# A change to a kernel

A Trainium2 kernel in raw Bass. Each change is traced through the code before it is run; then its result is given, and at the end why.

## The inputs

From the reference program:

~~~python
kernel_name = 'mk_gnn_resnorm_d4_gnn_r64_c579d6'
~~~

The reference program's inputs, by name, type and shape:

~~~text
x: float32 [100000, 64]
src: int32 [25000]
dst: int32 [25000]
edge_attr_2: float32 [25000, 2]
L0_gnn_proj_cosim: float32 [64, 64]
L0_gnn_W_ffn: float32 [64, 64]
L0_gnn_b_ffn: float32 [64]
L1_gnn_W_fc: float32 [64, 64]
L1_gnn_W_attn: float32 [1, 386]
L1_gnn_W_edge: float32 [2, 2]
L1_gnn_W_e2n: float32 [64, 2]
L1_gnn_W_m1: float32 [64, 64]
L1_gnn_W_m2: float32 [64, 64]
L2_gnn_W: float32 [64, 256]
L2_gnn_att_src: float32 [1, 4, 64]
L2_gnn_att_dst: float32 [1, 4, 64]
L2_gnn_bias: float32 [64]
L3_gnn_W1: float32 [128, 64]
L3_gnn_b1: float32 [64]
L3_gnn_W2: float32 [64, 64]
L3_gnn_b2: float32 [64]
~~~

## The kernel

This version passes the check below. Parts that the changes do not touch are left out, as marked.

~~~python
import numpy as np
from contextlib import ExitStack
from functools import partial
import concourse.bass as bass
from concourse import mybir
N, D, E = 100000, 64, 25000
SE = 1024
NS = (E + SE - 1) // SE
EP = NS * SE
LASTC = E - (NS - 1) * SE
HW = 512
NG = N // SE
RC = EP // 128
HEADS = 4
# ... lines 15 to 17 left out
PARTS = 3
FAR = 1 << 20
F32, I32, U8, BF16 = mybir.dt.float32, mybir.dt.int32, mybir.dt.uint8, mybir.dt.bfloat16
A = mybir.AluOpType
ACT = mybir.ActivationFunctionType
AX = mybir.AxisListType.X
# ... lines 24 to 28 left out
def merge(*streams):
    at = [[next(g), i, g] for i, g in enumerate(streams)]
# ... lines 31 to 38 left out
    for _ in merge(*streams):
        pass
def pairs(eng, *makers):
    with eng.Fori(0, NS // 2) as i:
        side_by_side(*(m(2 * i + par, par, i + 1) for par in range(2) for m in makers))
    side_by_side(*(m(NS - 1, 0, NS // 2 + 1) for m in makers))
# ... lines 45 to 49 left out
        for d, stage in reversed(list(enumerate(stages))):
# ... lines 51 to 68 left out
        for d, stage in reversed(list(enumerate(nodes))):
# ... lines 70 to 75 left out
        for d, stage in owns:
# ... lines 77 to 89 left out
def of(S, par):
    return lambda name: S(f"{name}{par}")
def settle(eng, sem):
    eng.sem_inc(sem, 1)
# ... lines 94 to 97 left out
def build(nc, a, out):
    ctx = ExitStack()
    with ctx:
        def sb(name, shape, dt=F32):
            return ctx.enter_context(nc.sbuf_tensor(name, shape, dt))
        def dram(name, shape, dt=F32):
            return nc.dram_tensor(name, shape, dt, kind="Internal").ap()
        class Sems:
            def __init__(self, prefix):
                self.prefix, self.made = prefix, {}
            def __call__(self, name):
                if name not in self.made:
                    self.made[name] = nc.alloc_semaphore(name=self.prefix + name)
                return self.made[name]
            def done(self):
# ... lines 113 to 119 stand in the diff
        XD = sb("XD", [128, NS * HW])
        XS = sb("XS", [128, NS * HW])
        SAME = sb("SAME", [128, NS * HW], U8)
        MORE = sb("MORE", [128, NS * HW], U8)
        src_i = sb("src_i", [128, 8 * NS], I32)
# ... lines 125 to 129 left out
        GA = sb("GA", [128, 2, HW])
        GB = sb("GB", [128, 2, HW])
# ... lines 132 to 140 left out
        W = [[work[:, (par * NW + i) * HW:(par * NW + i + 1) * HW] for i in range(NW)] for par in range(2)]
# ... lines 142 to 145 left out
        stat = sb("stat", [128, 8, NS])
        red = sb("red", [128, 32])
# ... lines 148 to 154 left out
        wfc = sb("wfc", [128, 128])
        chain = sb("chain", [128, 128])
        wh = [sb(f"wh{h}", [128, 128]) for h in range(HEADS)]
        w1d = sb("w1d", [128, 128])
        w1s = sb("w1s", [128, 128])
# ... lines 160 to 166 stand in the diff
        SMALL = [small[:, par, :] for par in range(2)]
        P = [ctx.enter_context(nc.psum_tensor(f"P{i}", [128, HW], F32)) for i in range(8)]
        BN = [[P[4 * par][:, :], P[4 * par + 2][:, :], P[4 * par + 3][:, :]] for par in range(2)]
        bff, relub, bias2, b1, b2, eps_t, eps_2 = (vec[:, i:i + 1] for i in (0, 1, 2, 4, 5, 6, 7))
        SRC = [XN[:, :, :].rearrange("p a c -> p (a c)").bitcast(I32), src_wide[:, :]]
        spread = sb("spread", [PARTS * 2 * HEADS, (HEADS + 1) * 128], BF16)
        spread_g = lambda g: spread[:, g * 128:(g + 1) * 128]
# ... lines 174 to 180 stand in the diff
        row_neg = sb("row_neg", [128, RC])
        row_last = sb("row_last", [128, RC])
        ends = sb("ends", [128, 2 * HEADS])
        carry = cols[0:HEADS, 0, 0:512].bitcast(F32)
        carry_in = sb("carry_in", [128, HEADS])
        def gather_ends(pool, s):
            for buf, look in ((GA, src_i), (GB, dst_i)):
                for j in range(8):
                    pool.indirect_dma_start(buf[:, s % 2, j * D:(j + 1) * D], None, a["x"],
                                            bass.IndirectOffsetOnAxis(ap=look[:, s * 8 + j:s * 8 + j + 1], axis=0)
                                            ).then_inc(SA(f"gathered{s % 2}"), 16)
        S, SA = Sems("su_"), Sems("a_")
# ... lines 193 to 199 left out
        before, grow, rest = XS[:, 0:RC].bitcast(I32), XS[:, 256:256 + RC], XS[:, 512:512 + RC]
        with nc.Block() as block:
# ... lines 202 to 204 left out
            def _(sp):
                def ld(dst, src):
                    sp.dma_start(dst, src).then_inc(S("load"), 16)
# ... lines 208 to 211 left out
                for h in range(2):
                    lo, hi = h * 64, h * 64 + 64
# ... lines 214 to 232 left out
                sp.wait_ge(S("load"), loads[0])
                sp.sem_inc(S("loaded"), 1)
                sp.wait_ge(S("fill"), 1)
                sp.dma_start(table[0][EP:2 * EP, :].rearrange("(p c) f -> p (c f)", p=128), XD[:, :]).then_inc(S("init"), 16)
                sp.wait_ge(S("init"), 16)
            @block.gpsimd
            def _(pool):
                pool.iota(row_i[:, :].rearrange("p (s j) -> p s j", j=8), [[SE, NS], [1, 8]], base=0,
                          channel_multiplier=8).then_inc(S("iota"), 1)
                pool.memset(XD[:, :], 0.0).then_inc(S("fill"), 1)
                pool.wait_ge(S("index_ready"), 1)
                for s in range(2):
                    gather_ends(pool, s)
            @block.vector
            def _(dve):
                step = [0]
                def link(ins):
                    step[0] += 1
                    ins.then_inc(S("dve"), 1)
                    dve.wait_ge(S("dve"), step[0])
# ... lines 253 to 257 left out
                dve.nop().then_inc(S("blocks_zero"), 1)
# ... lines 259 to 265 left out
                dve.nop().then_inc(S("zero"), 1)
# ... lines 267 to 270 left out
                dve.nop().then_inc(S("index_ready"), 1)
# ... lines 272 to 299 left out
                for h in range(2):
                    lo, hi = h * 64, h * 64 + 64
                    cols = lambda base: two_l[lo:hi, base + h:base + h + 7:2]
                    link(dve.tensor_copy(cols(0), sml[lo:hi, 0:4]))
                    link(dve.tensor_copy(cols(32), sml[lo:hi, 4:8]))
                    link(dve.tensor_copy(cols(40), sml[lo:hi, 8:12]))
                link(dve.tensor_tensor(w1d[:, :], W1a, w1s[:, :], A.subtract))
                dve.nop().then_inc(S("folded"), 1)
                dve.wait_ge(S("pe"), 1)
                link(dve.tensor_copy(CW, P[0][:, 0:128]))
# ... lines 310 to 318 stand in the diff
                dve.wait_ge(S("pe"), 2)
                link(dve.tensor_copy(chain[:, :], P[4][:, 0:128]))
                link(dve.tensor_reduce(red[:, 0:1], bias_row[:, :], AX, A.add))
                link(dve.tensor_scalar(red[:, 1:2], red[:, 0:1], 1.0 / D, None, A.mult))
                link(dve.tensor_scalar(bias_row[:, :], bias_row[:, :], red[:, 1:2], None, A.subtract))
            @block.tensor
            def _(pe):
# ... lines 326 to 331 left out
                for k in range(2):
                    last = pe.matmul(P[3][:, 4 + 2 * k:6 + 2 * k], Wmn[:, k, :], Blk[:, 1 + k:5 + k:3], start=True, stop=True)
                last.then_inc(S("pe"), 1)
# ... lines 335 to 339 left out
            def _(act):
                act.wait_ge(S("blocks_zero"), 1)
                for lo in (0, 64):
                    for t, name in blocks:
                        act.dma_start(t[lo:lo + 64, lo:lo + 64], a[name]).then_inc(S("block_load"), 16)
                    for k in range(HEADS):
                        act.dma_start(wh[k][lo:lo + 64, lo:lo + 64], a["w2l"][:, k * D:(k + 1) * D]).then_inc(S("block_load"), 16)
                act.wait_ge(S("pet"), 1)
                act.activation(wk[0][:, 0:128], P[5][:, 0:128], ACT.Copy).then_inc(S("cwt"), 1)
        S.done()
        def at(t, s):
            return t[:, bass.ds(s * HW, HW)]
# ... lines 352 to 361 left out
        def transpose4(pe, dst, src):
            for q in range(4):
                ins = pe.transpose(dst[:, q * 128:(q + 1) * 128], src[:, q * 128:(q + 1) * 128], ident[:, :])
            return ins
        def seg_scan(dve, T, k, V, F, m, op0, op1):
            dve.tensor_tensor_scan(F[0:64, :], m[0:64, :], V[0:64, :], car[0:64, :], op0, op1).then_inc(T("scan0"), 1)
            dve.wait_ge(T("scan0"), k)
            dve.tensor_copy(car[64:128, :], F[0:64, HW - 1:HW]).then_inc(T("mid_carry"), 1)
# ... lines 370 to 372 left out
            dve.tensor_copy(car[0:64, :], F[64:128, HW - 1:HW]).then_inc(T("next_carry"), 1)
# ... lines 374 to 376 left out
        def norm_pe(pe, T, s, par, k, far=False):
# ... lines 378 to 383 left out
        def back_pe(pe, T, s, par, k):
            yield 0
            pe.wait_ge(T("emb"), k)
            pe.wait_ge(T("kept"), k)
            transpose4(pe, P[4 * par + 3], W[par][6]).then_inc(T("x_fm"), 1)
        def keeping(dve, S):
            for par in range(2):
                dve.sem_inc(S(f"kept{par}"), 1)
        def norm_act(act, T, s, par, k, far=False):
            yield 1
            act.wait_ge(T("centred"), k)
            act.activation(W[par][5], norm_bank(par, far)[:, :], ACT.Square).then_inc(T("square"), 1)
            yield 3
            act.wait_ge(T("variance"), k)
            act.activation(small[:, par, 8:16], small[:, par, 0:8], ACT.Sqrt, scale=1.0 / D, bias=eps_t).then_inc(T("deviation"), 1)
        def norm_dve(dve, T, s, par, k, free="stored", count=None, far=False):
            yield 2
            dve.wait_ge(T("square"), k)
            dve.tensor_reduce(small[:, par, 0:8], rows(W[par][5]), AX, A.add).then_inc(T("variance"), 1)
# ... lines 403 to 413 left out
            dve.scalar_tensor_tensor(at(XD, s), at(MORE, s), 0.0, P[4 * par + 3][:, ::-1], A.is_equal, A.mult).then_inc(T("kept"), 1)
        def store_table(sp, T, table_k, s, par, k, step=0):
# ... lines 416 to 424 left out
        BACK = [W[0][5], W[1][5]]
        def pass_back(dve, S, run=None):
# ... lines 427 to 430 left out
            def body(s, par, k, n):
# ... lines 432 to 434 left out
                for h in (1, 0):
                    lo, hi = 64 * h, 64 * h + 64
# ... lines 437 to 444 left out
            else:
                def stage(T, s, par, k):
                    yield 0
                    body(s, par, k, 2 * k - 1 + par)
# ... lines 449 to 454 left out
        def zero_carry(dve, S, value=0.0):
            dve.memset(car[:, :], value).then_inc(S("carry_start"), 1)
            dve.wait_ge(S("carry_start"), 1)
        def sm(par, k, n=1):
# ... lines 459 to 495 left out
        def node_pe0(pe, T, n, par, k):
# ... lines 497 to 500 left out
            pe.sem_inc(T("xn_free"), 1)
        def node_pe1(pe, T, n, par, k):
            yield from dense_pe(pe, T, par, k, 0)
        def node_act0(act, T, n, par, k):
            yield 4
            act.wait_ge(T("xt"), k)
            act.activation(W[par][0], BN[par][0], ACT.Identity, bias=relub).then_inc(T("vt"), 1)
# ... lines 508 to 513 left out
        def node_act3(act, T, n, par, k):
            yield 0
            act.wait_ge(T("y"), k)
            act.activation(W[par][4], W[par][2], ACT.Square).then_inc(T("sq2"), 1)
# ... lines 518 to 527 left out
        def node_dve3(dve, T, n, par, k):
            yield 1
            dve.wait_ge(T("sq2"), k)
            dve.tensor_reduce(sm(par, 4), rows(W[par][4]), AX, A.add).then_inc(T("ss2"), 1)
# ... lines 532 to 548 left out
        def nodes_sync(sp, S, base, *owns):
            def load(T, n, par, k):
# ... lines 551 to 556 left out
            for par in range(2):
                sp.sem_inc(S(f"out_stored{par}"), 16)
# ... lines 559 to 562 left out
        def nodes_tensor(pe, S, base, *owns):
            for par in range(2):
                pe.sem_inc(S(f"xn_free{par}"), 1)
            paced(pe, S, only(base, None, partial(node_pe0, pe), partial(node_pe1, pe)), owns)
        def nodes_scalar(act, S, base, *owns):
            paced(act, S, only(base, None, partial(node_act0, act), partial(node_act1, act), partial(node_act2, act), partial(node_act3, act)), owns)
        def nodes_vector(dve, S, base, *owns):
            paced(dve, S, only(base, None, None, None, partial(node_dve2, dve), partial(node_dve3, dve)), owns)
        def softmax_rows(block, S, logits, weights, K, slope, own):
            view = lambda i: work[:, i * 1024:i * 1024 + K * RC].rearrange("p (h c) -> p h c", h=K)
            L, T, R, X = (view(i) for i in range(4))
            LO, XO = (g[:, :, :].rearrange("p a c -> p (a c)")[:, 0:K * RC].rearrange("p (h c) -> p h c", h=K) for g in (GA, GB))
            half = [work[:, 4096 + i * 512:4096 + i * 512 + K * RC // 2].bitcast(BF16) for i in range(PARTS)]
            rest = work[:, 4096 + 6 * 512:4096 + 6 * 512 + K * RC]
# ... lines 577 to 586 stand in the diff
                        sp.dma_start(weights[part * K + h, :].rearrange("(p c) -> p c", p=128),
                                     half[part][:, h * RC:(h + 1) * RC]).then_inc(S("store"), 16)
                sp.wait_ge(S("store"), 16 * K * PARTS)
            rounds = [0]
            @block.vector
            def _(dve):
                step = [0]
                def link(ins):
                    step[0] += 1
                    ins.then_inc(S("dve"), 1)
                    dve.wait_ge(S("dve"), step[0])
                def scan(src, dst, mask, op0, op1, start, down=False):
# ... lines 599 to 607 left out
                    dve.nop().then_inc(S("ends"), 1)
                    dve.wait_ge(S("ends_row"), r)
                    link(dve.tensor_copy(carry[0:K, 0:256], P[0][0:K, 0:256]))
                    link(dve.memset(carry[0:K, 256:385], start))
                    into = carry[0:K, 256:384] if down else carry[0:K, 257:385]
                    link(dve.tensor_tensor_scan(d(into), d(carry[0:K, 128:256]), d(carry[0:K, 0:128]), start, op0, op1))
                    dve.nop().then_inc(S("carry"), 1)
                    dve.wait_ge(S("carry_in"), r)
                    link(dve.tensor_copy(carry_in[:, 0:K], P[1][:, 0:K]))
                    for h in range(K):
                        link(dve.tensor_tensor_scan(d(dst[:, h, :]), d(mask[:, :]), d(src[:, h, :]), carry_in[:, h:h + 1], op0, op1))
# ... lines 619 to 629 stand in the diff
                if own:
                    link(dve.scalar_tensor_tensor(LO, LO, slope, LO, A.mult, A.max))
                    link(dve.tensor_tensor(R, R, LO, A.max))
                    link(dve.tensor_tensor(LO, LO, R, A.subtract))
                link(dve.tensor_tensor(L, L, R, A.subtract))
                dve.nop().then_inc(S("shifted"), 1)
                dve.wait_ge(S("exp"), 1 + own)
# ... lines 637 to 648 left out
                dve.nop().then_inc(S("weights"), 1)
            @block.scalar
            def _(act):
                act.wait_ge(S("shifted"), 1)
                act.activation(X, L, ACT.Exp).then_inc(S("exp"), 1)
                if own:
                    act.activation(XO, LO, ACT.Exp).then_inc(S("exp"), 1)
            @block.tensor
            def _(pe):
                for r, down in enumerate((False, True, False, True)):
                    pe.wait_ge(S("ends"), r + 1)
                    pe.transpose(P[0][0:K, 0:128], ends[:, 0:K], ident[:, :])
                    pe.transpose(P[0][0:K, 128:256], ends[:, HEADS:HEADS + K], ident[:, :]).then_inc(S("ends_row"), 1)
                    pe.wait_ge(S("carry"), r + 1)
                    src = carry[0:K, 257:385] if down else carry[0:K, 256:384]
                    pe.transpose(P[1][:, 0:K], src, ident[0:K, 0:K]).then_inc(S("carry_in"), 1)
        with nc.Block() as block:
            @block.gpsimd
            def _(pool):
                for s in range(2, NS):
                    pool.wait_ge(SA(f"slot_free{s % 2}"), s // 2)
                    gather_ends(pool, s)
# ... lines 671 to 674 left out
            def _(pe):
                def edge(T, s, par, k):
# ... lines 677 to 682 left out
                    transpose4(pe, ends_bank(par, 1), GB[:, par, :]).then_inc(T("ends_fm"), 1)
# ... lines 684 to 688 left out
                    pe.sem_inc(T("slot_free"), 1)
# ... lines 690 to 708 left out
            def _(act):
                def edge(T, s, par, k):
                    bank = ends_bank(par, 0), ends_bank(par, 1)
                    hi, n_cols = (64, LASTC) if isinstance(s, int) and s == NS - 1 else (128, HW)
# ... lines 713 to 715 left out
                    act.activation(at(XD, s), bank[1], ACT.Copy).then_inc(T("ends"), 1)
                    act.activation(W[par][0], bank[0], ACT.Identity, bias=relub).then_inc(T("vt"), 1)
                    act.activation(W[par][1][0:hi, 0:n_cols], bank[0][0:hi, 0:n_cols], ACT.Square,
                                   accum_out=stat[0:hi, 0, bass.ds(s, 1)]).then_inc(T("sum_s"), 1)
                    act.wait_ge(T("sum_s"), k)
                    act.activation(W[par][1][0:hi, 0:n_cols], bank[1][0:hi, 0:n_cols], ACT.Square,
                                   accum_out=stat[0:hi, 1, bass.ds(s, 1)]).then_inc(T("sum_d"), 1)
# ... lines 723 to 796 left out
            def _(sp):
# ... lines 798 to 800 left out
                def load(T, s, par, k):
# ... lines 802 to 826 left out
        with nc.Block() as block:
# ... lines 828 to 830 left out
                def link(ins):
                    step[0] += 1
                    ins.then_inc(SB("dve"), 1)
                    dve.wait_ge(SB("dve"), step[0])
# ... lines 835 to 863 left out
            def _(pe):
                pe.wait_ge(SB("sums"), 1)
                pe.matmul(P[0][:, 0:2], ones[:, :], red[:, 0:2], start=True, stop=True).then_inc(SB("all"), 1)
            @block.scalar
            def _(act):
                act.wait_ge(SB("all"), 1)
                act.activation(red[:, 2:4], P[0][:, 0:2], ACT.Sqrt).then_inc(SB("norms"), 1)
        SB.done()
        S0 = Sems("c_")
        with nc.Block() as block:
            @block.gpsimd
            def _(pool):
                gather_rounds(pool, S0, look_i, table[0])
            @block.vector
            def _(dve):
                def gate(T, s, par, k):
                    yield 0
                    dve.tensor_tensor(W[par][0], at(XS, s), at(XD, s), A.mult).then_inc(T("product"), 1)
                    yield 4
                    dve.wait_ge(T("logit"), k)
                    dve.tensor_scalar(W[par][2], P[4 * par + 1][:, :], -5.0, 5.0, A.max, A.min).then_inc(T("clipped"), 1)
                def sums(T, s, par, k):
# ... lines 886 to 894 left out
                    dve.tensor_tensor(W[par][4], at(XD, s), W[par][3], A.add).then_inc(T("u"), 1)
# ... lines 896 to 898 left out
            def _(pe):
                for par in range(2):
                    pe.sem_inc(S0(f"slot_free{par}"), 1)
                def gate(T, s, par, k):
                    bank = P[4 * par + 1][:, :]
                    yield 1
                    pe.wait_ge(T("product"), k)
                    pe.matmul(bank, proj[:, :], W[par][0], start=True, stop=True).then_inc(T("cos"), 1)
                    yield 3
                    pe.wait_ge(T("relu"), k)
                    pe.matmul(bank, total[:, :], W[par][1], start=True, stop=True).then_inc(T("logit"), 1)
                def sums(T, s, par, k):
                    bank = P[4 * par][:, :]
                    yield 0
                    pe.wait_ge(T("gathered"), k * 128)
                    transpose4(pe, bank, GA[:, par, :]).then_inc(T("sums_fm"), 1)
                    pe.wait_ge(T("sums_fm"), k)
                    pe.sem_inc(T("slot_free"), 1)
                    yield 2
                    pe.wait_ge(T("scan1"), k)
                    pe.matmul(bank, wffn[:, :], W[par][7], start=True, stop=True).then_inc(T("ffn_mm"), 1)
                pipelined(pe, S0, gate, sums, partial(norm_pe, pe), partial(back_pe, pe))
            @block.scalar
            def _(act):
                def gate(T, s, par, k):
                    yield 2
                    act.wait_ge(T("cos"), k)
                    act.activation(W[par][1], P[4 * par + 1][:, :], ACT.Relu, scale=inv_scale).then_inc(T("relu"), 1)
# ... lines 927 to 929 left out
                def sums(T, s, par, k):
                    yield 3
                    act.wait_ge(T("ffn_mm"), k)
                    act.activation(W[par][3], P[4 * par][:, :], ACT.Relu, bias=bff).then_inc(T("ffn"), 1)
                pipelined(act, S0, gate, sums, partial(norm_act, act))
            @block.sync
            def _(sp):
                storing(sp, S0)
                pipelined(sp, S0, None, None, lambda T, s, par, k: store_table(sp, T, table[1], s, par, k, 6))
# ... lines 939 to 983 stand in the diff
                sp.dma_start(W[par][1][64 * h:64 * h + 2, :], a["attr"][:, bass.ds(s * SE + h * HW, HW)]).then_inc(T("eat"), 16)
        def load_weights(sp, T, w, par, s):
            for h in range(2):
                sp.dma_start(weight_rows[par][h:2 * w.shape[0]:2, :], w[:, bass.ds(s * SE + h * HW, HW)]).then_inc(T("weights"), 16)
        S2 = Sems("e_")
        with nc.Block() as block:
            @block.vector
            def _(dve):
                step = [0]
                def link(ins):
# ... lines 994 to 1024 stand in the diff
                link(dve.tensor_scalar(m, P[0][:, 4:8], 1.0 / E, None, A.mult))
                link(dve.scalar_tensor_tensor(red[:, 12:16], m, -1.0, m, A.mult, A.max))
                dve.nop().then_inc(S2("abs"), 1)
                link(dve.tensor_scalar(red[:, 16:20], m, 0.0, None, A.is_gt))
                link(dve.tensor_scalar(red[:, 20:24], m, 0.0, None, A.is_lt))
                link(dve.tensor_tensor(red[:, 16:20], red[:, 16:20], red[:, 20:24], A.subtract))
                dve.wait_ge(S2("root"), 1)
                link(dve.tensor_tensor(red[:, 16:20], red[:, 16:20], red[:, 24:28], A.mult))
                link(dve.tensor_tensor(red[:, 16:20], red[:, 16:20], grad[:, :], A.mult))
                link(dve.tensor_reduce(red[:, 28:29], red[:, 16:20], AX, A.add))
                dve.nop().then_inc(S2("weighted"), 1)
                dve.wait_ge(S2("shifted"), 1)
                link(dve.tensor_copy(shift, P[0][:, 8:9]))
            @block.gpsimd
            def _(pool):
                pool.memset(small[:, 0, 0:4:2], 0.5).then_inc(S2("exponents"), 1)
                pool.memset(small[:, 0, 1:4:2], 1.0 / 3.0).then_inc(S2("exponents"), 1)
                pool.wait_ge(S2("exponents"), 2)
                pool.wait_ge(S2("abs"), 1)
                pool.tensor_tensor(red[:, 24:28], red[:, 12:16], small[:, 0, 0:4], A.pow).then_inc(S2("root"), 1)
            @block.tensor
# ... lines 1046 to 1105 stand in the diff
            softmax_rows(block, SF, logit1_d, weight1_d, 1, 0.01, False)
        SF.done()
        S3 = Sems("g_")
        with nc.Block() as block:
            @block.sync
            def _(sp):
                storing(sp, S3)
                def load(T, s, par, k):
                    yield 0
                    sp.wait_ge(T("in_free"), k)
                    load_attributes(sp, T, s, par)
                    load_weights(sp, T, weight1_d, par, s)
                pipelined(sp, S3, load, None, None, lambda T, s, par, k: store_table(sp, T, table[2], s, par, k, 6))
                all_stored(sp, S3)
            @block.tensor
            def _(pe):
                pe.wait_ge(S3("start"), 1)
                def message(T, s, par, k):
                    yield 0
                    pe.matmul(P[4 * par][:, :], wfc[:, :], at(XS, s), start=True, stop=False)
                    pe.wait_ge(T("eat"), k * 32)
                    pe.wait_ge(T("weights"), k * 32)
                    pe.matmul(P[4 * par + 1][:, :], spread_all, weight_rows[par][0:2 * PARTS, :], start=True, stop=True).then_inc(T("weights_fm"), 1)
                    pe.matmul(P[4 * par][:, :], eprj[:, :], W[par][1], start=False, stop=True).then_inc(T("message"), 1)
                pipelined(pe, S3, None, message, None, partial(norm_pe, pe), partial(back_pe, pe))
            @block.vector
            def _(dve):
# ... lines 1133 to 1135 left out
                for par in range(2):
                    dve.sem_inc(S3(f"in_free{par}"), 1)
                dve.sem_inc(S3("start"), 1)
                zero_carry(dve, S3)
                def message(T, s, par, k):
# ... lines 1141 to 1145 left out
                    dve.sem_inc(T("in_free"), 1)
                def summed(T, s, par, k):
# ... lines 1148 to 1150 left out
                    dve.tensor_tensor(W[par][4], at(XD, s), F, A.add).then_inc(T("u"), 1)
# ... lines 1152 to 1154 left out
            def _(act):
                def message(T, s, par, k):
                    yield 1
                    act.wait_ge(T("weights_fm"), k)
                    act.activation(W[par][0], P[4 * par + 1][:, :], ACT.Copy).then_inc(T("weights_kept"), 1)
                pipelined(act, S3, None, message, None, partial(norm_act, act))
        S3.done()
        S4 = Sems("h_")
        with nc.Block() as block:
            @block.gpsimd
            def _(pool):
                gather_rounds(pool, S4, look_i, table[2])
            @block.vector
            def _(dve):
                pass_back(dve, S4, lambda stage: nodes_vector(dve, S4, NODES, (2, stage)))
            @block.tensor
            def _(pe):
                for par in range(2):
                    pe.sem_inc(S4(f"slot_free{par}"), 1)
                    pe.sem_inc(S4(f"read{par}"), 1)
                def states(T, s, par, k):
# ... lines 1176 to 1178 left out
                    transpose4(pe, P[4 * par + 1], GA[:, par, :]).then_inc(S4(f"fm{par}"), 1)
                    pe.wait_ge(S4(f"fm{par}"), k)
                    pe.sem_inc(S4(f"slot_free{par}"), 1)
                def logits(T, s, par, k):
                    yield 2
                    pe.wait_ge(S4(f"fm_kept{par}"), k)
                    pe.wait_ge(S4(f"back_free{par}"), k + 1)
                    pe.matmul(P[4 * par + 1][0:24, :], two_l[:, 0:24], at(XS, s), start=True, stop=False)
                    pe.matmul(P[4 * par + 1][0:24, :], two_l[:, 24:48], at(XD, (NS - 1) - s), start=False, stop=True).then_inc(S4(f"parts{par}"), 1)
                nodes_tensor(pe, S4, NODES, (2, states), (3, logits))
            @block.scalar
            def _(act):
                def states(T, s, par, k):
# ... lines 1192 to 1194 left out
                    act.wait_ge(S4(f"fm{par}"), k)
                    act.activation(at(XS, s), P[4 * par + 1][:, :], ACT.Copy).then_inc(S4(f"fm_kept{par}"), 1)
                def logits(T, s, par, k):
                    yield 3
                    act.wait_ge(S4(f"row_free{par}"), k)
                    act.wait_ge(S4(f"parts{par}"), k)
                    act.activation(W[par][7][0:24, :], P[4 * par + 1][0:24, :], ACT.Copy).then_inc(S4(f"read{par}"), 1)
                nodes_scalar(act, S4, NODES, (2, states), (3, logits))
            @block.sync
            def _(sp):
                for par in range(2):
                    sp.sem_inc(S4(f"row_free{par}"), 1)
                def logits(T, s, par, k):
                    yield 5
                    sp.wait_ge(S4(f"read{par}"), k + 1)
                    for h in range(2):
                        sp.dma_start(logit2_d[0:HEADS, bass.ds(s * SE + h * HW, HW)], W[par][7][h:8:2, :]).then_inc(S4(f"rows_stored{par}"), 16)
                        sp.dma_start(logit2_d[HEADS:3 * HEADS, bass.ds(((NS - 1) - s) * SE + h * HW, HW)], W[par][7][8 + h:24:2, :]).then_inc(S4(f"rows_stored{par}"), 16)
# ... lines 1213 to 1225 left out
        with nc.Block() as block:
            @block.sync
            def _(sp):
                storing(sp, S5)
                def load(T, s, par, k):
                    yield 0
                    sp.wait_ge(T("weights_free"), k)
                    load_weights(sp, T, weight2_d, par, s)
                pipelined(sp, S5, load, None, None, lambda T, s, par, k: store_table(sp, T, table[3], s, par, k, 6))
                all_stored(sp, S5)
# ... lines 1236 to 1284 left out
            def _(act):
                def kept(T, s, par, k):
                    base = HEADS * (k - 1)
                    for g in range(HEADS):
                        yield (1, 1, 4, 4)[g]
                        act.wait_ge(T("weights_fm"), base + g + 1)
                        if g >= 2:
                            act.wait_ge(T("scaled"), base + g - 1)
                        elif not (isinstance(k, int) and k < 2):
                            act.wait_ge(T("scaled"), base - 2 + g + 1)
                        act.activation(KEPT(par, g), WB(par, g), ACT.Copy).then_inc(T("weights_kept"), 1)
                pipelined(act, S5, None, kept, None, partial(norm_act, act, far=True))
# ... lines 1297 to 1300 left out
            def _(dve):
                pass_back(dve, S8)
            @block.scalar
            def _(act):
                supers(act, lambda s, par, k, n: keep_back(act, S8, s, par, n))
        S8.done()
        S6 = Sems("k_")
        with nc.Block() as block:
# ... lines 1309 to 1336 left out
            def _(dve):
                zero_carry(dve, S6, -BIG)
                def stream(T, s, par, k):
# ... lines 1340 to 1360 left out
            def _(pe):
                for par in range(2):
                    pe.sem_inc(S6(f"slot_free{par}"), 1)
                def stream(T, s, par, k):
                    bank = [P[4 * par + i][:, :] for i in range(2)]
# ... lines 1366 to 1382 left out
            def _(act):
                def stream(T, s, par, k):
                    yield 1
                    act.wait_ge(T("fm"), k)
                    act.activation(W[par][1], P[4 * par][:, :], ACT.Copy).then_inc(T("fm_kept"), 1)
                    yield 3
                    act.wait_ge(T("hidden_mm"), k)
                    act.activation(W[par][2], P[4 * par + 1][:, :], ACT.Relu, bias=b1).then_inc(T("hidden"), 1)
                pipelined(act, S6, stream, partial(norm_act, act))
def kernel(**inputs):
# ... lines 1393 to 1395 left out
    src, dst = x["src"], x["dst"]
# ... lines 1397 to 1405 left out
    row = np.arange(PARTS * 2 * HEADS)[:, None]
    to_half = row % 2 == np.arange(128)[None] // D
    spread = np.concatenate([to_half & (row // 2 % HEADS == g) for g in range(HEADS)] + [to_half], axis=1)
    attr = np.zeros((2, EP), np.float32)
# ... lines 1410 to 1430 left out
~~~

## The check

Each version is built for the chip and then run in the instruction-level simulator with its race detector on. The run must end, and the outputs must be finite and agree with the reference within bounds. A version can fail by a data race, a semaphore race, a deadlock, NaN or inf, wrong values, a read of memory that it has not written, or a refusal by the build. The simulator fills memory that was never written with NaN and refuses most reads of bytes that still belong to an earlier tile.

## Change 1, to the kernel above

~~~diff
--- before.py
+++ after.py
@@ -113,7 +113,7 @@
                 nc.clear_and_free_semaphores(list(self.made.values()))
                 nc.all_engine_barrier()
         table = [dram(f"table{k}", [2 * EP, D]) for k in range(4)]
-        logit1_d = dram("logit1_d", [EP])
+        logit1_d = dram("logit1_d", [2, EP])
         weight1_d = dram("weight1_d", [PARTS, EP], BF16)
         logit2_d = dram("logit2_d", [3 * HEADS, EP])
         weight2_d = dram("weight2_d", [PARTS * HEADS, EP], BF16)
@@ -160,7 +160,7 @@
         w2 = sb("w2", [128, 128])
         eprj = sb("eprj", [128, 128])
         keep = sb("keep", [128, 128])
-        one_l = sb("one_l", [128, 6])
+        one_l = sb("one_l", [128, 12])
         two_l = sb("two_l", [128, 48])
         vec = sb("vec", [128, 16])
         XNS = [XN[:, par, :] for par in range(2)]
@@ -174,7 +174,7 @@
         spread_all = spread[0:2 * PARTS, HEADS * 128:(HEADS + 1) * 128]
         weight_rows = [GA[0:PARTS * 2 * HEADS, par, 0:HW // 2].bitcast(BF16) for par in range(2)]
         bias_row = sb("bias_row", [128, D])
-        inv_scale, mu_s, mu_d, shift = (vec[:, i:i + 1] for i in range(8, 12))
+        inv_scale, about, shift = (vec[:, i:i + 1] for i in (8, 9, 11))
         grad = sb("grad", [128, 4])
         row_same = sb("row_same", [128, RC])
         row_more = sb("row_more", [128, RC])
@@ -310,9 +310,9 @@
                 for h in range(2):
                     lo, hi = h * 64, h * 64 + 64
                     for c in range(2):
-                        link(dve.tensor_copy(one_l[lo:hi, 2 * c + h:2 * c + h + 1], P[1][lo:hi, (0, 3)[c]:(0, 3)[c] + 1]))
+                        link(dve.tensor_copy(one_l[lo:hi, 6 * c + h:6 * c + h + 1], P[1][lo:hi, (0, 3)[c]:(0, 3)[c] + 1]))
                     link(dve.tensor_copy(eprj[lo:lo + 2, lo:hi], P[2][lo:lo + 2, 0:64]))
-                    link(dve.tensor_copy(one_l[lo:lo + 2, 4 + h:5 + h], P[2][lo:lo + 2, 64:65]))
+                    link(dve.tensor_copy(one_l[lo:lo + 2, 8 + h:9 + h], P[2][lo:lo + 2, 64:65]))
                 for k in range(2):
                     link(dve.tensor_copy(grad[:, k:k + 3:2], P[3][:, 4 + 2 * k:6 + 2 * k]))
                 dve.nop().then_inc(S("cw"), 1)
@@ -577,10 +577,9 @@
             all_ = lambda m: m[:, :].rearrange("p (o c) -> p o c", o=1).to_broadcast([128, K, RC])
             @block.sync
             def _(sp):
-                for t, lo in ((L, 0), (T, K), (LO, 2 * K)) if own else ((L, 0),):
+                for t, lo in ((L, 0), (T, K), (LO, 2 * K)) if own else ((L, 0), (T, K)):
                     for h in range(K):
-                        src = logits[lo + h, :] if own else logits
-                        sp.dma_start(t[:, h, :], src.rearrange("(p c) -> p c", p=128)).then_inc(S("load"), 16)
+                        sp.dma_start(t[:, h, :], logits[lo + h, :].rearrange("(p c) -> p c", p=128)).then_inc(S("load"), 16)
                 sp.wait_ge(S("weights"), 1)
                 for part in range(PARTS):
                     for h in range(K):
@@ -619,11 +618,11 @@
                 def spread(t, dst):
                     link(dve.tensor_tensor(t, t, all_(row_last), A.mult))
                     scan(t, dst, row_more, A.mult, A.add, 0.0, down=True)
-                dve.wait_ge(S("load"), 16 * K * (1 + 2 * own))
+                dve.wait_ge(S("load"), 16 * K * (2 + own))
                 if own:
                     link(dve.tensor_tensor(L, L, T, A.add))
                 else:
-                    link(dve.tensor_scalar(L, L, shift, None, A.add))
+                    link(dve.scalar_tensor_tensor(L, L, shift, T, A.add, A.add))
                 link(dve.scalar_tensor_tensor(L, L, slope, L, A.mult, A.max))
                 scan(L, T, row_neg, A.add, A.max, -BIG)
                 spread(T, R)
@@ -939,45 +938,119 @@
                 all_stored(sp, S0)
         S0.done()
         S1 = Sems("d_")
+        EAT = [GB[:, par, :] for par in range(2)]
+        ROW = [W[par][6] for par in range(2)]
+        own_bank = lambda par: P[4 * par + 1]
+        whole = lambda s, last: not (isinstance(s, int) and s == last)
         with nc.Block() as block:
             @block.gpsimd
             def _(pool):
                 gather_rounds(pool, S1, look_i, table[1])
             @block.vector
             def _(dve):
-                pass_back(dve, S1, lambda stage: nodes_vector(dve, S1, 0, (2, stage)))
+                for par in range(2):
+                    dve.memset(EAT[par], 0.0).then_inc(S1("eat0"), 1)
+                dve.wait_ge(S1("eat0"), 2)
+                for par in range(2):
+                    dve.sem_inc(S1(f"eat_free{par}"), 1)
+                def cube(side):
+                    def stage(T, s, par, k):
+                        if side == 0 and isinstance(s, int) and s == 0:
+                            yield -1
+                            dve.wait_ge(S1("first_mean"), 1)
+                            dve.tensor_scalar(about, own_bank(0)[:, 0:1], -1.0 / HW, None, A.mult).then_inc(S1("about"), 1)
+                        yield 4
+                        tile = (s, (NS - 1) - s)[side]
+                        n, c = (128, HW) if whole(s, (NS - 1, 0)[side]) else (64, LASTC)
+                        SQ = W[par][7 + side][0:n, 0:c]
+                        dve.wait_ge(S1(f"square{side}{par}"), k)
+                        dve.scalar_tensor_tensor(SQ, own_bank(par)[0:n, 0:c], about[0:n, :], SQ, A.add, A.mult,
+                                                 accum_out=stat[0:n, 5 + 2 * side, bass.ds(tile, 1)]).then_inc(S1(f"cube{side}{par}"), 1)
+                    return stage
+                pass_back(dve, S1, lambda stage: nodes_vector(dve, S1, 0, (2, stage), (3, cube(0)), (4, cube(1))))
             @block.tensor
             def _(pe):
                 for par in range(2):
                     pe.sem_inc(S1(f"slot_free{par}"), 1)
-                    pe.sem_inc(S1(f"fm_kept{par}"), 1)
                 def states(T, s, par, k):
                     yield 2
                     pe.wait_ge(S1(f"gathered{par}"), k * 128)
-                    pe.wait_ge(S1(f"fm_kept{par}"), k)
-                    transpose4(pe, P[4 * par + 1], GA[:, par, :]).then_inc(S1(f"fm{par}"), 1)
+                    if not (isinstance(k, int) and k == 1):
+                        pe.wait_ge(S1(f"row{par}"), k - 1)
+                    transpose4(pe, own_bank(par), GA[:, par, :]).then_inc(S1(f"fm{par}"), 1)
                     pe.wait_ge(S1(f"fm{par}"), k)
                     pe.sem_inc(S1(f"slot_free{par}"), 1)
-                nodes_tensor(pe, S1, 0, (2, states))
+                def src_z(T, s, par, k):
+                    yield 2
+                    pe.wait_ge(S1(f"fm_kept{par}"), k)
+                    if isinstance(s, int) and s == 0:
+                        pe.matmul(own_bank(0)[:, 0:1], wfc[:, :], stat[:, 2, 0:1], start=True, stop=True).then_inc(S1("first_mean"), 1)
+                        pe.wait_ge(S1("about"), 1)
+                    pe.matmul(own_bank(par)[:, :], wfc[:, :], at(XS, s), start=True, stop=True).then_inc(S1(f"z0{par}"), 1)
+                def dst_z(T, s, par, k):
+                    yield 3
+                    pe.wait_ge(S1(f"cube0{par}"), k)
+                    pe.wait_ge(S1(f"back_free{par}"), k + 1)
+                    pe.matmul(own_bank(par)[:, :], wfc[:, :], at(XD, (NS - 1) - s), start=True, stop=True).then_inc(S1(f"z1{par}"), 1)
+                def logits(T, s, par, k):
+                    yield 3
+                    pe.wait_ge(S1(f"cube1{par}"), k)
+                    pe.wait_ge(S1(f"eat{par}"), k * 32)
+                    pe.matmul(own_bank(par)[0:4, :], one_l[:, 0:4], at(XS, s), start=True, stop=False)
+                    pe.matmul(own_bank(par)[0:4, :], one_l[:, 4:8], at(XD, (NS - 1) - s), start=False, stop=False)
+                    pe.matmul(own_bank(par)[0:4, :], one_l[:, 8:12], EAT[par], start=False, stop=True).then_inc(S1(f"logit{par}"), 1)
+                    pe.wait_ge(S1(f"logit{par}"), k)
+                    pe.sem_inc(S1(f"eat_free{par}"), 1)
+                nodes_tensor(pe, S1, 0, (2, states), (3, src_z), (4, dst_z), (5, logits))
             @block.scalar
             def _(act):
+                def kept(out, src, n, c, column):
+                    if (n, c) == (128, HW):
+                        return act.activation(out, src, ACT.Copy, accum_out=column)
+                    act.activation(W[0][8 if src is BACK[0] else 7][0:n, 0:c], src[0:n, 0:c], ACT.Copy, accum_out=column)
+                    return act.activation(out, src, ACT.Copy)
                 def states(T, s, par, k):
                     yield 2
                     r_ = (NS - 1) - s
                     act.wait_ge(S1("back_carry0"), 2 * k - 1 + par)
-                    hi, c = (64, LASTC) if isinstance(s, int) and s == 0 else (128, HW)
-                    act.activation(W[par][8][0:hi, 0:c], BACK[par][0:hi, 0:c], ACT.Copy, accum_out=stat[0:hi, 3, bass.ds(r_, 1)])
-                    act.activation(at(XD, r_), BACK[par], ACT.Copy).then_inc(S1(f"back_free{par}"), 1)
+                    n, c = (128, HW) if whole(s, 0) else (64, LASTC)
+                    kept(at(XD, r_), BACK[par], n, c, stat[0:n, 3, bass.ds(r_, 1)]).then_inc(S1(f"back_free{par}"), 1)
                     yield 5
                     act.wait_ge(S1(f"fm{par}"), k)
-                    hi, c = (64, LASTC) if isinstance(s, int) and s == NS - 1 else (128, HW)
-                    bank = P[4 * par + 1]
-                    act.activation(W[par][7][0:hi, 0:c], bank[0:hi, 0:c], ACT.Copy, accum_out=stat[0:hi, 2, bass.ds(s, 1)])
-                    act.activation(at(XS, s), bank[:, :], ACT.Copy).then_inc(S1(f"fm_kept{par}"), 1)
-                nodes_scalar(act, S1, 0, (2, states))
+                    n, c = (128, HW) if whole(s, NS - 1) else (64, LASTC)
+                    kept(at(XS, s), own_bank(par)[:, :], n, c, stat[0:n, 2, bass.ds(s, 1)]).then_inc(S1(f"fm_kept{par}"), 1)
+                def square(side):
+                    def stage(T, s, par, k):
+                        yield 4
+                        tile = (s, (NS - 1) - s)[side]
+                        n, c = (128, HW) if whole(s, (NS - 1, 0)[side]) else (64, LASTC)
+                        act.wait_ge(S1(f"z{side}{par}"), k)
+                        act.activation(W[par][7 + side][0:n, 0:c], own_bank(par)[0:n, 0:c], ACT.Square, bias=about[0:n, :],
+                                       accum_out=stat[0:n, 4 + 2 * side, bass.ds(tile, 1)]).then_inc(S1(f"square{side}{par}"), 1)
+                    return stage
+                def logits(T, s, par, k):
+                    yield 6
+                    act.wait_ge(S1(f"logit{par}"), k)
+                    if not (isinstance(k, int) and k == 1):
+                        act.wait_ge(S1(f"row_stored{par}"), 32 * (k - 1))
+                    act.activation(ROW[par][0:4, :], own_bank(par)[0:4, :], ACT.Copy).then_inc(S1(f"row{par}"), 1)
+                nodes_scalar(act, S1, 0, (2, states), (3, square(0)), (4, square(1)), (5, logits))
             @block.sync
             def _(sp):
-                nodes_sync(sp, S1, 0)
+                def attributes(T, s, par, k):
+                    yield 1
+                    sp.wait_ge(S1(f"eat_free{par}"), k)
+                    for h in range(2):
+                        sp.dma_start(EAT[par][64 * h:64 * h + 2, :], a["attr"][:, bass.ds(s * SE + h * HW, HW)]).then_inc(S1(f"eat{par}"), 16)
+                def logits(T, s, par, k):
+                    yield 3
+                    sp.wait_ge(S1(f"row{par}"), k)
+                    for i, tile in enumerate((s, (NS - 1) - s)):
+                        sp.dma_start(logit1_d[i, bass.ds(tile * SE, SE)].rearrange("(a c) -> a c", a=2),
+                                     ROW[par][2 * i:2 * i + 2, :]).then_inc(S1(f"row_stored{par}"), 16)
+                nodes_sync(sp, S1, 0, (2, attributes), (6, logits))
+                for par in range(2):
+                    sp.wait_ge(S1(f"row_stored{par}"), 32 * (NS // 2 + 1 - par))
         S1.done()
         def load_attributes(sp, T, s, par):
             for h in range(2):
@@ -994,31 +1067,30 @@
                     step[0] += 1
                     ins.then_inc(S2("dve"), 1)
                     dve.wait_ge(S2("dve"), step[0])
-                for par in range(2):
-                    link(dve.memset(W[par][1], 0.0))
-                    dve.sem_inc(S2(f"eat_free{par}"), 1)
                 link(dve.tensor_reduce(red[:, 0:2], stat[:, 2:4, :], AX, A.add))
                 dve.nop().then_inc(S2("sums"), 1)
+                link(dve.tensor_reduce(red[:, 20:24], stat[:, 4:8, :], AX, A.add))
+                link(dve.memset(red[0:64, 30:31], float((NS - 1) * HW + LASTC)))
+                link(dve.memset(red[64:128, 30:31], float((NS - 1) * HW)))
                 dve.wait_ge(S2("folded"), 1)
                 link(dve.tensor_copy(red[:, 2:4], P[0][:, 0:2]))
                 dve.nop().then_inc(S2("means"), 1)
                 dve.wait_ge(S2("mu"), 1)
-                link(dve.tensor_scalar(vec[:, 9:11], P[1][:, 0:2], -1.0 / E, None, A.mult))
-                dve.nop().then_inc(S2("mu_ready"), 1)
-                def stream(s, par, k):
-                    T = of(S2, par)
-                    hi, c = (64, LASTC) if isinstance(s, int) else (128, HW)
-                    yield 2
-                    for side, mu in enumerate((mu_s, mu_d)):
-                        dve.wait_ge(T(f"square{side}"), k)
-                        dve.scalar_tensor_tensor(W[par][5 + side][0:hi, 0:c], P[4 * par + side][0:hi, 0:c], mu[0:hi, :],
-                                                 W[par][3 + side][0:hi, 0:c], A.add, A.mult,
-                                                 accum_out=stat[0:hi, 5 + 2 * side, bass.ds(s, 1)]).then_inc(T(f"cube{side}"), 1)
-                pairs(dve, stream)
-                for par in range(2):
-                    dve.wait_ge(S2(f"cube1{par}"), NS // 2 + 1 - par)
-                    dve.wait_ge(S2(f"square1{par}"), NS // 2 + 1 - par)
-                link(dve.tensor_reduce(red[:, 4:8], stat[:, 4:8, :], AX, A.add))
+                zs, off, n = red[:, 8:10], red[:, 10:12], red[:, 30:31]
+                link(dve.tensor_scalar(off, P[1][:, 0:2], -1.0 / E, None, A.mult))
+                link(dve.scalar_tensor_tensor(zs, n.to_broadcast([128, 2]), about, P[1][:, 2:4], A.mult, A.add))
+                link(dve.tensor_scalar(off, off, about, None, A.subtract))
+                m2, m3 = red[:, 20:24:2], red[:, 21:25:2]
+                q = red[:, 12:14]
+                link(dve.tensor_scalar(q, off, n, None, A.mult))
+                link(dve.scalar_tensor_tensor(red[:, 14:16], zs, 2.0, q, A.mult, A.add))
+                link(dve.tensor_tensor(red[:, 14:16], red[:, 14:16], off, A.mult))
+                link(dve.tensor_tensor(red[:, 4:8:2], red[:, 14:16], m2, A.add))
+                link(dve.scalar_tensor_tensor(red[:, 16:18], zs, 3.0, q, A.mult, A.add))
+                link(dve.tensor_tensor(red[:, 16:18], red[:, 16:18], off, A.mult))
+                link(dve.scalar_tensor_tensor(red[:, 16:18], m2, 3.0, red[:, 16:18], A.mult, A.add))
+                link(dve.tensor_tensor(red[:, 16:18], red[:, 16:18], off, A.mult))
+                link(dve.tensor_tensor(red[:, 5:9:2], red[:, 16:18], m3, A.add))
                 dve.nop().then_inc(S2("moment_sums"), 1)
                 dve.wait_ge(S2("moments"), 1)
                 m = red[:, 8:12]
@@ -1046,60 +1118,13 @@
             def _(pe):
                 pe.wait_ge(S2("sums"), 1)
                 pe.matmul(P[0][:, 0:2], fold[:, :], red[:, 0:2], start=True, stop=True).then_inc(S2("folded"), 1)
+                pe.matmul(P[1][:, 2:4], wfc[:, :], red[:, 0:2], start=True, stop=True)
                 pe.wait_ge(S2("means"), 1)
                 pe.matmul(P[1][:, 0:2], wfc[:, :], red[:, 2:4], start=True, stop=True).then_inc(S2("mu"), 1)
-                pe.wait_ge(S2("mu_ready"), 1)
-                def stream(s, par, k):
-                    T = of(S2, par)
-                    bank = [P[4 * par + i] for i in range(3)]
-                    yield 0
-                    pe.matmul(bank[0][:, :], wfc[:, :], at(XS, s), start=True, stop=True).then_inc(T("z"), 1)
-                    pe.matmul(bank[1][:, :], wfc[:, :], at(XD, s), start=True, stop=True).then_inc(T("z"), 1)
-                    pe.matmul(bank[2][0:2, :], one_l[:, 0:2], at(XS, s), start=True, stop=False)
-                    pe.matmul(bank[2][0:2, :], one_l[:, 2:4], at(XD, s), start=False, stop=False)
-                    pe.wait_ge(T("eat"), k * 32)
-                    pe.matmul(bank[2][0:2, :], one_l[:, 4:6], W[par][1], start=False, stop=True).then_inc(T("logit"), 1)
-                    yield 3
-                    pe.wait_ge(T("logit"), k)
-                    pe.sem_inc(T("eat_free"), 1)
-                    pe.wait_ge(T("cube1"), k)
-                    pe.wait_ge(T("row"), k)
-                pairs(pe, stream)
                 pe.wait_ge(S2("moment_sums"), 1)
                 pe.matmul(P[0][:, 4:8], fold[:, :], red[:, 4:8], start=True, stop=True).then_inc(S2("moments"), 1)
                 pe.wait_ge(S2("weighted"), 1)
                 pe.matmul(P[0][:, 8:9], total[:, :], red[:, 28:29], start=True, stop=True).then_inc(S2("shifted"), 1)
-            @block.scalar
-            def _(act):
-                def stream(s, par, k):
-                    T = of(S2, par)
-                    hi, c = (64, LASTC) if isinstance(s, int) else (128, HW)
-                    yield 1
-                    act.wait_ge(T("z"), 2 * k)
-                    for side, mu in enumerate((mu_s, mu_d)):
-                        act.activation(W[par][3 + side][0:hi, 0:c], P[4 * par + side][0:hi, 0:c], ACT.Square, bias=mu[0:hi, :],
-                                       accum_out=stat[0:hi, 4 + 2 * side, bass.ds(s, 1)]).then_inc(T(f"square{side}"), 1)
-                    yield 2
-                    act.wait_ge(T("logit"), k)
-                    act.wait_ge(T("row_free"), k)
-                    act.activation(W[par][2][0:2, :], P[4 * par + 2][0:2, :], ACT.Copy).then_inc(T("row"), 1)
-                pairs(act, stream)
-            @block.sync
-            def _(sp):
-                for par in range(2):
-                    sp.sem_inc(S2(f"row_free{par}"), 1)
-                def stream(s, par, k):
-                    T = of(S2, par)
-                    yield -1
-                    sp.wait_ge(T("eat_free"), k)
-                    load_attributes(sp, T, s, par)
-                    yield 3
-                    sp.wait_ge(T("row"), k)
-                    sp.dma_start(logit1_d[bass.ds(s * SE, SE)].rearrange("(a c) -> a c", a=2), W[par][2][0:2, :]).then_inc(T("stored"), 16)
-                    yield 5
-                    sp.wait_ge(T("stored"), k * 16)
-                    sp.sem_inc(T("row_free"), 1)
-                pairs(sp, stream)
         S2.done()
         SF = Sems("f_")
         with nc.Block() as block:
~~~

### Trace

1. The hunks, in order.
 - logit1_d grows to [2, EP]. one_l grows to 12 columns, and its c=1 and attribute columns move to 6–7 and 8–9.
 - mu_s and mu_d (vec 9, 10) give way to about (vec 9).
 - softmax_rows loads a second row into T when not own, waits 16*K*(2+own), and adds T.
 - Block S1 gains first_mean/about, src_z, dst_z, logits and attribute loads. They use own_bank P[1]/P[5], EAT = GB, ROW = W[par][6], SQ = W[par][7]/W[par][8], and new semaphores.
 - Block S2 loses its streams and gets a moment shift in red.

2. Constants. EP = 25600, NS = 25, LASTC = 25000 − 24·1024 = 424. Tile 24 is therefore valid only in partitions 0–63, columns 0–423. Parity 0 has 13 tiles and parity 1 has 12, which equals `NS // 2 + 1 - par`.

3. one_l. Output rows 0–3 of the logit bank come from columns 0:4 on XS, 4:8 on XD and 8:12 on EAT.
 - c=0 writes columns 0, 1, so source goes to rows 0, 1. c=1 writes 6, 7, which is offset 2, 3 of 4:8, so destination goes to rows 2, 3. Attributes at 8, 9 go to rows 0, 1.
 - Source and attributes are tile s; destination is tile 24−s. The store uses `ROW[par][2 * i:2 * i + 2, :]` with tile (s, 24−s). Rows and tiles agree.
 - The zeroing of one_l is in left-out lines, as it was for six columns.

4. Softmax for K=1. Two loads give 32, and the wait is 16·1·(2+0) = 32. For own it stays 16K·3. L becomes (L+shift)+T, and only the later scan overwrites T. Row indices lo+h are 0 and 1 in a two-row tensor. This agrees.

5. own_bank chain for par 0. BN uses P[0], P[2], P[3], so P[1] and P[5] are outside it.
 - PE transposes and increments fm. ACT waits fm, copies to XS and increments fm_kept. PE waits fm_kept and writes z0.
 - ACT Square waits z0 and increments square0. DVE waits square0, reads the bank and increments cube0. PE waits cube0 and writes z1.
 - The same pattern leads through square1 and cube1, after which PE writes the logits. ACT waits logit, copies and increments row. `pe.wait_ge(S1(f"row{par}"), k - 1)` guards the next transpose.
 - Each change of engine on the bank carries a wait on an engine-attached increment, so no PSUM collision is found here.

6. First mean. PE waits fm_kept0 ≥ 1, so stat[:, 2, 0:1] is written: tile 0 is whole and takes the single ACTIVATE with accum_out. The one-column matmul overwrites bank column 0 after ACT has read it. DVE waits first_mean, writes about, and PE waits about before z0. ACT sees about through z00, and later tiles follow in PE order. The `yield -1` wait on DVE needs PE's src_z of that same step, which needs ACT's copy from an earlier depth. No printed DVE instruction later in that step is needed for it.

7. Does the pacing deadlock? states(s) at depth 2 needs row(s−2), made at depth 5.
 - If tiles advanced every node step, states(s) would run at step s+2 and row(s−2) at s+3, which would hang.
 - NG is 97 groups over two blocks (base 0 and NODES) against 25 tiles, which suggests two node steps per tile. Then states(s) is at 2s+2 and row(s−2) at 2s+1, which is earlier.
 - On that spacing dst_z(s) at 2s+4 follows cube0(s) at 2s+3, and logits at 2s+5 follow cube1 at 2s+4. The attribute load of s at 2s+2 follows eat_free from s−2 at 2s+1. ACT's row(s) at 2s+5 follows row_stored from 2s+2.
 - Inside a step the yields also descend properly: PE z1 at 3, ACT square at 4, DVE cube at 4. The body of paced is left out, so this rests on the two-step reading.

8. Semaphores.
 - eat: two DMAs of 16 per tile, waited at 32k. The next pair is issued only after eat_free, which follows the completed logit.
 - row_stored: two DMAs per tile, with ACT waiting 32(k−1) before the next row. The end waits 32·13 and 32·12 close both.
 - The Trainium skill's DMA page warns against reading an intermediate count when two transfers share a semaphore. Only full pair totals are waited here, with no further pair in flight.
 - back_free is waited at k+1, the form block S4 uses too. Its initial increment is left out.

9. Scratch.
 - SQ is written by ACT and updated in place by DVE. The next Square on the parity follows row, which follows cube1, so reuse is ordered.
 - kept() for s = 24 writes W[0][7] after fm, hence after row of tile 22. For s = 0 it writes W[0][8], and later writers follow through back_free.
 - `src is BACK[0]` holds, since the same list object is passed.
 - EAT is memset whole before eat_free, so its untouched rows are zero rather than unwritten. GA alone carries states' gathers.
 - Whether left-out node or pass_back lines use W[par][6] cannot be seen.

10. Moments. Let d = z + about, with about = −(first tile mean) per partition.
 - zs = n·about + wfc·sums = Σd. off = −mean − about, q = off·n.
 - The second is (2zs+q)·off + m2. The third is ((3zs+q)·off + 3m2)·off + m3. Both are the exact expansions of Σ(d+off)² and Σ(d+off)³.
 - n is 24·512+424 for partitions 0–63 and 24·512 above, matching the accumulated areas.
 - stat 4:8 is square, cube, square, cube, so 20:24:2 and 21:25:2 select m2 and m3. The results fill red 4, 6 and 5, 7 as before. The fold then joins the halves.

11. S2 operands. `P[1][:, 2:4]` and later `P[1][:, 0:2]` share a bank. The second start clears bits, not data, by the Trainium skill's PSUM page, and the first result is complete. DVE waits mu, raised by the later matmul, and matmuls complete in order. Each DVE instruction has at most one PSUM tensor input. The removed streams take their waits with them: eat_free, row_free and cube are no longer waited in S2.

12. Removed memset of W[par][1] in S2. S3 multiplies all of W[par][1] by eprj, which has weight only on the attribute rows. The lines before S3's in_free are left out. The bytes have been written earlier, so an unwritten read is not shown.

13. Weighing. No fault was followed to a failure. The riskiest new access is the repeated use of P[4·par+1] by three engines, closed by the cube0, cube1 and row waits. The remaining risk is a hang if the unseen pacing differs, or an unseen use of W[par][6]. The forecast is that the run ends with agreeing values.

Verdict before the run: it passes the check (chance of passing: 79 in 100).

### Result

The version failed with a semaphore race.

~~~text
SemaphoreRace: PE (I-5184) waits for semaphore $102 d_eat0 >= 32, which can be met part-way through SP (I-6058) (incremented it to 18), SP (I-6059) (incremented it to 34): on hardware the wait may pass before all of it has landed.
~~~

## Trying a fix

Two uses share one semaphore name. The added memset loop raises `S1("eat0")` by 1 for each of the two EAT buffers, and the attribute loads raise `S1(f"eat{par}")`, which for par 0 is again d_eat0. The count thus stands at 2 before SP's first DMA. SP I-6058 takes it to 18 and I-6059 to 34, while PE I-5184 waits for 32, that is `k * 32` with k = 1. The total can read 32 with I-6059 only partly landed. The memset's `.then_inc(S1("eat0"), 1)` sets this off. A repair must let d_eat0 count DMA increments only. Giving the memsets their own name does so for every k; an offset in PE's wait would be needed for parity 0 alone. No other printed S1 names collide.

~~~diff
--- before.py
+++ after.py
@@ -950,6 +950,6 @@
             def _(dve):
                 for par in range(2):
-                    dve.memset(EAT[par], 0.0).then_inc(S1("eat0"), 1)
-                dve.wait_ge(S1("eat0"), 2)
+                    dve.memset(EAT[par], 0.0).then_inc(S1("cleared"), 1)
+                dve.wait_ge(S1("cleared"), 2)
                 for par in range(2):
                     dve.sem_inc(S1(f"eat_free{par}"), 1)
~~~

With the memsets on d_cleared, d_eat0 reaches 32k only when both DMAs of tile k have landed in full, and the next pair waits for eat_free, which follows PE's wait. The patch takes one more semaphore, a small risk. A left-out line using the same name is unlikely. The larger risk is a fault behind this one, in the unprinted pacing or in scratch shared with the node stages. Passing is likelier than not. Chance of passing: 77 in 100.

The patched version passed the check.

The run confirms the cause: with the memsets on a name of their own, the race is gone and the outputs agree. The patch cures the fault and gives up no overlap and no part of the change. The forecast's doubts about the unprinted pacing and scratch rested on left-out lines, and no failure from them appeared. The sentence "A repair must let d_eat0 count DMA increments only" is too strict: a wait for `k * 32 + 2` at parity 0 would also be met only after both DMAs have landed in full. The patched version was not run on a chip.

## Why change 1 failed

The deciding rule is on the Trainium skill's DMA page: each participating engine posts its own +1, and only the full count means that all data has landed. Before the change, block S2 counted its clearing memsets on `S2("dve")` through `link`, so its attribute semaphore held DMA increments alone. By that page a chip could read attribute values that have not landed, so wrong logits are possible there.

The trace in hindsight. Step 8 is the false step: "eat: two DMAs of 16 per tile, waited at 32k." It counted only the DMA increments and assumed that `eat0` still stood at zero when the first DMA was issued. Step 9 used the memset ("EAT is memset whole before eat_free") without recording which semaphore it raised.

The printed `if name not in self.made` shows that equal names share a semaphore, and the literal name stands in the DVE block of the same diff, so the sum was open to hand counting.

Step 8 even cited the warning about intermediate counts, then closed with "Only full pair totals are waited here", which is false for par 0. Step 13 carried this on: it named only a hang and an unseen use of `W[par][6]` as the remaining risk.

Step 7's "The body of paced is left out, so this rests on the two-step reading" left the pacing an inference; the patched version keeps the same pacing and passes, so the pacing was not the fault.

To carry over. When semaphores are looked up by name, expand each formatted name for every value it can take and sum all increments to it from zero before checking a wait, above all where DMA increments share it.
